# Moving the DVE-transposed top-row probability blocks into `top` by direct SBUF-to-SBUF DMAs, with the semaphore counts around that move

A Trainium2 kernel in raw Bass, reviewed for correctness before it was run.

## The reference

~~~python
import numpy as np
import jax
import jax.numpy as jnp
def _softmax(x, axis=-1):
    return jax.nn.softmax(x, axis=axis)
def _gelu(x):
    return jax.nn.gelu(x, approximate=True)
def _silu(x):
    return jax.nn.silu(x)
def _sigmoid(x):
    return jax.nn.sigmoid(x)
def _layernorm(x, axis=-1, eps=1e-05):
    m = jnp.mean(x, axis=axis, keepdims=True)
    v = jnp.var(x, axis=axis, keepdims=True)
    return (x - m) / jnp.sqrt(v + eps)
def _scatter_add(tgt, idx, src, axis=0):
    return tgt.at[idx].add(src)
def _segment_sum(src, seg, n):
    return jax.ops.segment_sum(src, seg, n)
kernel_name = 'mk_adaln_d1_jaxref_r8_9622e4'
def setup_inputs(seed: int=0):
    np.random.seed(seed)
    _w = jnp.asarray
    def _L0_attn_setup():
        import jax, jax.numpy as jnp
        import numpy as np
        HEADS, HEAD_SIZE, FREQS, MAX_PERIOD = (16, 64, 32, 1250)
        D_MODEL = 128
        NEG_INF = -1000000000.0
        def sinusoid_embedding(seq_len, frequencies, max_period):
            pos = np.arange(seq_len, dtype=np.float64)[:, None]
            idx = np.arange(frequencies)[None, :]
            inv_freq = max_period ** (-(idx // 2 * 2) / frequencies)
            angle = pos * inv_freq
            table = np.where(idx % 2 == 0, np.sin(angle), np.cos(angle))
            return table.astype(np.float32)
        def relative_causal(scores):
            L = scores.shape[-1]
            d = jnp.clip(jnp.arange(L)[:, None] - jnp.arange(L)[None, :], 0, L - 1)
            return jnp.take_along_axis(scores, d[None, None, :, :], axis=-1)
        key = jax.random.key(seed)
        ks = jax.random.split(key, 4)
        u = np.sqrt(3.0)
        inp = jax.random.normal(ks[0], (2, 256, D_MODEL), dtype=jnp.float32)
        qkv = jax.random.uniform(ks[1], (D_MODEL, 3, HEADS, HEAD_SIZE), jnp.float32, -u, u)
        q_bias = jnp.zeros((HEADS, HEAD_SIZE), jnp.float32)
        positional = jax.random.uniform(ks[2], (FREQS, HEADS, HEAD_SIZE), jnp.float32, -u, u)
        out_kernel = jax.random.uniform(ks[3], (HEADS * HEAD_SIZE, D_MODEL), jnp.float32, -u, u)
        out_bias = jnp.zeros((D_MODEL,), jnp.float32)
        return {'input': inp, 'qkv': qkv, 'q_bias': q_bias, 'positional': positional, 'out_kernel': out_kernel, 'out_bias': out_bias}
    _L0_attn_in = _L0_attn_setup()
    def _L0_ffn_setup():
        import jax, jax.numpy as jnp
        import numpy as np
        B, S, D, H, E = (8, 256, 128, 512, 16)
        key = jax.random.key(seed)
        ks = jax.random.split(key, 4)
        sd = 1.0 / np.sqrt(D).astype(np.float32)
        sh = 1.0 / np.sqrt(H).astype(np.float32)
        return {'x': jax.random.normal(ks[0], (B, S, D), jnp.float32), 'Wg': jax.random.normal(ks[1], (D, E), jnp.float32) * sd, 'bg': jnp.zeros((E,), jnp.float32), 'W1': jax.random.normal(ks[2], (E, D, H), jnp.float32) * sd, 'b1': jnp.zeros((E, H), jnp.float32), 'W2': jax.random.normal(ks[3], (E, H, D), jnp.float32) * sh, 'b2': jnp.zeros((E, D), jnp.float32)}
    _L0_ffn_in = _L0_ffn_setup()
    _L0_c = _w((lambda *s: np.random.randn(*s).astype(np.float32) * 0.05)(8, 128))
    _L0_wmod = _w((lambda *s: np.random.randn(*s).astype(np.float32) * 0.05)(128, 6 * 128) * 128 ** (-0.5))
    _d = {'L0_attn_input': _L0_attn_in['input'], 'L0_attn_qkv': _L0_attn_in['qkv'], 'L0_attn_q_bias': _L0_attn_in['q_bias'], 'L0_attn_positional': _L0_attn_in['positional'], 'L0_attn_out_kernel': _L0_attn_in['out_kernel'], 'L0_attn_out_bias': _L0_attn_in['out_bias'], 'L0_ffn_Wg': _L0_ffn_in['Wg'], 'L0_ffn_bg': _L0_ffn_in['bg'], 'L0_ffn_W1': _L0_ffn_in['W1'], 'L0_ffn_b1': _L0_ffn_in['b1'], 'L0_ffn_W2': _L0_ffn_in['W2'], 'L0_ffn_b2': _L0_ffn_in['b2'], 'L0_c': _L0_c, 'L0_wmod': _L0_wmod}
    _x0 = _d['L0_attn_input']
    _d['L0_attn_input'] = jax.random.normal(jax.random.fold_in(jax.random.key(seed), 1), (8, 512, 128), dtype=_x0.dtype)
    del _x0
    return _d
def reference(L0_attn_input, L0_attn_qkv, L0_attn_q_bias, L0_attn_positional, L0_attn_out_kernel, L0_attn_out_bias, L0_ffn_Wg, L0_ffn_bg, L0_ffn_W1, L0_ffn_b1, L0_ffn_W2, L0_ffn_b2, L0_c, L0_wmod):
    def _L0_attn_ref(input, qkv, q_bias, positional, out_kernel, out_bias):
        import jax, jax.numpy as jnp
        import numpy as np
        HEADS, HEAD_SIZE, FREQS, MAX_PERIOD = (16, 64, 32, 1250)
        D_MODEL = 128
        NEG_INF = -1000000000.0
        def sinusoid_embedding(seq_len, frequencies, max_period):
            pos = np.arange(seq_len, dtype=np.float64)[:, None]
            idx = np.arange(frequencies)[None, :]
            inv_freq = max_period ** (-(idx // 2 * 2) / frequencies)
            angle = pos * inv_freq
            table = np.where(idx % 2 == 0, np.sin(angle), np.cos(angle))
            return table.astype(np.float32)
        def relative_causal(scores):
            L = scores.shape[-1]
            d = jnp.clip(jnp.arange(L)[:, None] - jnp.arange(L)[None, :], 0, L - 1)
            return jnp.take_along_axis(scores, d[None, None, :, :], axis=-1)
        b, s, x = input.shape
        n, h = (HEADS, HEAD_SIZE)
        w = qkv * (3.0 * x * h * n) ** (-0.25)
        q, k, v = jnp.einsum('bsx,xAnh->Abnsh', input, w)
        q = q + q_bias[:, None, :]
        a = jnp.einsum('bnqh,bnkh->bnqk', q, k) * h ** (-0.5)
        sins = jnp.asarray(np.sqrt(2.0) * sinusoid_embedding(s, FREQS, MAX_PERIOD))
        emb = jnp.einsum('sf,fnh->nsh', sins, positional * FREQS ** (-0.5))
        pos_scores = jnp.einsum('bnqh,nvh->bnqv', q, emb) * h ** (-0.5)
        a = a + relative_causal(pos_scores)
        mask = jnp.tril(jnp.ones((s, s), dtype=bool))
        a = jax.nn.softmax(jnp.where(mask, a, NEG_INF), axis=-1)
        o = jnp.einsum('bnqk,bnkh->bqnh', a, v).reshape(b, s, n * h)
        fan_in, fan_out = out_kernel.shape
        out = o @ (out_kernel * (fan_in * fan_out) ** (-0.25)) + out_bias
        return out
    def _L0_ffn_ref(x, Wg, bg, W1, b1, W2, b2):
        import jax, jax.numpy as jnp
        import numpy as np
        B, S, D, H, E = (8, 256, 128, 512, 16)
        d = x.shape[-1]
        xf = x.reshape(-1, d)
        n_tok = xf.shape[0]
        n_exp = Wg.shape[1]
        cap = -(-n_tok // n_exp)
        score = jax.nn.softmax(xf @ Wg + bg, axis=-1)
        gate = jnp.max(score, axis=-1)
        idx = jnp.argmax(score, axis=-1)
        onehot = jax.nn.one_hot(idx, n_exp, dtype=jnp.int32)
        pos = jnp.sum((jnp.cumsum(onehot, axis=0) - 1) * onehot, axis=-1)
        keep = pos < cap
        safe_pos = jnp.where(keep, pos, cap - 1)
        buf = jnp.zeros((n_exp, cap, d), x.dtype).at[idx, safe_pos].add(jnp.where(keep[:, None], xf, 0.0))
        h = jax.nn.relu(jnp.einsum('ecd,edh->ech', buf, W1) + b1[:, None, :])
        y = jnp.einsum('ech,ehd->ecd', h, W2) + b2[:, None, :]
        out = y[idx, safe_pos] * gate[:, None]
        out = jnp.where(keep[:, None], out, 0.0)
        return out.reshape(x.shape)
    x = L0_attn_input
    mod = (_silu(L0_c) @ L0_wmod).reshape(L0_c.shape[0], 6, 1, -1)
    sa, ca, ga, sb, cb, gb = (mod[:, 0], mod[:, 1], mod[:, 2], mod[:, 3], mod[:, 4], mod[:, 5])
    ga = (2 * (ga >= 0) - 1) * jnp.maximum(jnp.abs(ga), 0.25)
    gb = (2 * (gb >= 0) - 1) * jnp.maximum(jnp.abs(gb), 0.25)
    h = _layernorm(x, axis=-1) * (1 + ca) + sa
    x = x + ga * _L0_attn_ref(h, L0_attn_qkv, L0_attn_q_bias, L0_attn_positional, L0_attn_out_kernel, L0_attn_out_bias)
    h = _layernorm(x, axis=-1) * (1 + cb) + sb
    x = x + gb * _L0_ffn_ref(h, L0_ffn_Wg, L0_ffn_bg, L0_ffn_W1, L0_ffn_b1, L0_ffn_W2, L0_ffn_b2)
    return x
_drawn_inputs = setup_inputs
def setup_inputs(seed=0):
    import zlib
    import numpy as np
    out = dict(_drawn_inputs(seed))
    spreads = {'L0_attn_q_bias': (0.0, 0.8),
     'L0_attn_out_bias': (0.0, 0.32),
     'L0_ffn_bg': (0.0, 0.466),
     'L0_ffn_b1': (0.0, 0.8),
     'L0_ffn_b2': (0.0, 0.8)}
    factors = {'L0_attn_positional': 8.0}
    for name, (base, spread) in spreads.items():
        noise = np.random.default_rng([zlib.crc32(name.encode()), seed]).standard_normal(out[name].shape)
        drawn = base * np.exp(spread * noise) if base else spread * noise
        out[name] = jnp.asarray(drawn.astype(out[name].dtype))
    for name, factor in factors.items():
        out[name] = (out[name] * factor).astype(out[name].dtype)
    return out
~~~

## The kernel before

This version passed the check below.

Parts that the change does not touch are left out, as marked.

~~~python
from contextlib import ExitStack
import numpy as np
import concourse.bass as bass
from concourse import mybir
F32 = mybir.dt.float32
F32R = mybir.dt.float32r
BF16 = mybir.dt.bfloat16
U32 = mybir.dt.uint32
ALU = mybir.AluOpType
ACT = mybir.ActivationFunctionType
AX = mybir.AxisListType
P = 128
B, S, D = 8, 512, 128
HEADS, HD, FREQS = 16, 64, 32
PAIRS = HEADS // 2
NJ = B * PAIRS
TILES = B * S // P
QT = S // P
E, FF = 16, 512
CAP = B * S // E
NB = FF // P
ST = CAP // P
EPS = 1e-5
C_QKV = (3.0 * D * HD * HEADS) ** -0.25
C_OUT = (HEADS * HD * D) ** -0.25
NEG = -1e30
BIG = 3e38
WP = 2 * P + P
RW = 3 * D + 1
NOWHERE = 8 * B * S
GW = [S, 384, 384]
NSLOT = 5
EARLY = 3
LAGGING = 5
GROUPS = [[(q, 0) for q in range(4)], [(q, 1) for q in range(1, 4)], [(2, 2), (3, 2), (3, 3)]]
QOFF = [0, 128, 384, 768]
ROFF = [None, 0, 384, 640]
TOP = QT - 1
PAIRED = [[(0, 0), (1, 0), (2, 0)], [(1, 1), (2, 1), (2, 2)]]
LOFF = [0, 384, 640]
QUAD = 32
PW = 1280
V_FIRST = [(0, 0), (0, 3), (0, 1), (0, 2)]
V_OF = [(0, 0, 3)] + [(0, 1, t) for t in range(4)] + [(1, 0, t) for t in range(3)]
WALL = 3 * P + 2 * FREQS
KLO = 1
XHAT_FIRST = [(2, 1), (2, 3), (2, 6), (3, 2)]
TURN = [0, 1, 2, 4]
ORDER = [3, 2, 1, 0]
def program(nc, x_d, xt_d, wall_d, wv_d, cols_d, wo_d, bo_d, wg_d, bg_d, w1_d, w2_d, b2_d, wmod_d,
            consts_d, ktab_d, iota_d, out_d):
    ctx = ExitStack()
    with ctx:
        def sb(name, shape, dt=F32):
            return ctx.enter_context(nc.sbuf_tensor(name, shape, dt))
        def sem(name):
            return ctx.enter_context(nc.semaphore(name))
# ... lines 58 to 116 left out
        qx = sb("qx", [P, 2, S])
        qhi = sb("qhi", [P, 2, S - P], F32R)
        qlo = sb("qlo", [P, 2, S - P], F32R)
        kx = sb("kx", [P, 2, P])
        khi = sb("khi", [P, 2, S], F32R)
        klo = sb("klo", [P, 2, S], F32R)
        v = sb("v", [P, 2, QT, S])
        srow = sb("srow", [P, 4, S])
        nmax = sb("nmax", [P, 2, 8])
        sums = sb("sums", [P, 2, 8])
        rsum = sb("rsum", [P, 2, 8])
        prob = sb("prob", [P, 2, 2, PW])
        pt = sb("pt", [P, 2, 2 * 3 * P])
        quads = [raw[:, 8 * NB * D:8 * NB * D + S], wmod[:, 0:4, :].rearrange("p a d -> p (a d)")]
        top = sb("top", [P, 3, S])
        ohi = sb("ohi", [P, S], F32R)
        olo = sb("olo", [P, S], F32R)
        w1 = raw[:, 0:8 * NB * D].rearrange("p (r n d) -> p r n d", r=8, n=NB)
        w2 = prob[:, :, :, :].rearrange("p a b w -> p (a b w)")[:, 0:8 * NB * D] \
            .rearrange("p (r n d) -> p r n d", r=8, n=NB)
        w1hi, w1lo = (t[:, :, :].rearrange("p a w -> p (a w)")[:, 0:2 * NB * P]
                      .rearrange("p (i n d) -> p i n d", i=2, n=NB) for t in (whi, wlo))
        xhi, xlo = (t[:, :, 0:CAP] for t in (hhi, hlo))
        b2 = v[:, 0, :, :].rearrange("p t s -> p (t s)").rearrange("p (e d) -> p e d", e=E)
        xf = x[:, :, :].rearrange("p t d -> p (t d)")
        slots = xf[:, 0:NSLOT * ST * RW].rearrange("p (a t w) -> p a t w", a=NSLOT, t=ST)
        hid = srow[:, :, :].rearrange("p k s -> p (k s)").rearrange("p (a n c) -> p a n c", a=2, n=NB)
        ye = [row[:, 0:2, 0:D], row[:, 2:4, 0:D], xh[:, 0:2, :], xh[:, 2:4, :]]
        iota = qx[:, :, :].rearrange("p h s -> p (h s)")[:, 0:EARLY * CAP]
        onehot = [v[:, 1, :, 0:CAP], wvhi[:, :].rearrange("p (q c) -> p q c", c=CAP),
                  wvlo[:, :].rearrange("p (q c) -> p q c", c=CAP)]
        h2hi, h2lo = (t[:, :].rearrange("p (t d) -> p t d", d=D) for t in (vhi, vlo))
        yidx = sb("yidx", [P, 4, ST], U32)
        bank = [ctx.enter_context(nc.psum_tensor(f"bank{i}", [P, 512], F32)) for i in range(8)]
        scb, trb, prb, otb, opb = bank[0:2], bank[2:4], bank[4:6], bank[6], bank[7]
        free = [*trb, *prb, *scb]
        xtb = prb[1]
        half_o = [otb, scb[1]]
        V_INTO = [opb, prb[1], trb[0], trb[1]]
        xbuf = nc.dram_tensor("xbuf", [E * CAP, RW], F32).ap()
        moved = nc.dram_tensor("moved", [2, P, S], F32).ap()
        mod_dram = nc.dram_tensor("mod_rows", [B, 3 * D], F32).ap()
        names = ("ident vd consts open small wall0 wall1 wall2 w_v ktab kxt wlq x0 x1 wmod wmodb misc b2 wo zero "
                 "e_silu silu wg_mm bias klt klp flp x0b xr va0 rs0 xn0 t_x0 hn0 vh0 ql0 whp modR xtl xtb bga scr csum wgc fhi flo whi wlo wlo_k mod_mm modT mev mrow modb gates "
                 "rst1 rs1 xn t_x hn vhi vlo hld wv qh ql kl kt wos ol x2t t_a t_s nmr "
                 "sc tt ex rc nm nt tq put got tr evA evB pv oe qp qe kp ke vp ve op "
                 "dch pch va1 va2 x2 rst2 rs2 xh h2a h2 lt le lg lge lm lex oh gate gg pre prx idx scat filled x2st "
                 "xlh iota oneh h2h h2l lim nml tok xl0 xl1 xl2 xl3 xl4 thr w0 w1 w2 w3 w4 w5 w6 w7 w1h w1l tx xt xl hm hr ym y yi ysc0 ysc1 ysc2 ysc3").split()
        s = {n: sem("s_" + n) for n in names}
        class Chain:
            def __init__(self, eng, semaphore):
                self.eng, self.sem, self.n = eng, semaphore, 0
            def __call__(self, ins):
                self.n += 1
                ins.then_inc(self.sem, 1)
                self.eng.wait_ge(self.sem, self.n)
        def wait(eng, name, value):
            if value > 0:
                eng.wait_ge(s[name], value)
        def waits(eng, *pairs):
            for name, value in pairs:
                wait(eng, name, value)
        def batches(turn):
            for b in range(B):
                turn(b, b == 0, b == B - 1)
        def q_cols(a0, a1, h):
            return (slice(None), slice(a0, a1), slice(h * P, h * P + HD))
        def q_raw(a0, a1, h):
            return (slice(None), slice(a0, a1), slice(h * HD, (h + 1) * HD))
        def g_of(tile, a0, a1):
            return tile[:, a0:a1, 0:2 * P].rearrange("p a (h c) -> p a h c", h=2)[:, :, :, HD:P]
        def g_mm(a0, a1):
            i = a0 // 4
            into = (scb[1] if a0 == 0 else trb[0], opb)[i]
            return into[:, (a0 - 4 * i) * P:(a1 - 4 * i) * P].rearrange("p (a h w) -> p a h w", h=2, w=HD)
        def b_mm(a0):
            return (prb[1] if a0 == 0 else otb)[HD:P, 480:496].rearrange("p (h a) -> p h a", h=2)
        def one(tile, b, *rest):
            return tile[(slice(None), bass.ds(b, 1)) + rest]
        lmax, esum, gate, emax, where, late, tmp1, tmp2 = (rsm[:, i, :] for i in range(8))
        def top_of(par, h):
            return top[:, 2 if h else par, :]
        def group_last(h, g):
            return top[:, 1 + h, :] if g == 0 else pt[:, h, ROFF[g]:ROFF[g] + GW[g]]
        def rows_last(h, k, c0, c1):
            return top[:, 1 + h, c0:c1] if k == 0 else pt[:, h, ROFF[k] + c0 - k * P:ROFF[k] + c1 - k * P]
# ... lines 203 to 206 left out
        def _(sp):
# ... lines 208 to 210 left out
            sp.dma_start(wall[:, 0:1, :], wall_d[:, 0:1, :]).then_inc(s["wall0"], 16)
            sp.dma_start(h2T[HD:P, :], ktab_d).then_inc(s["ktab"], 16)
            sp.dma_start(consts[:, 512:], consts_d[:, 128:]).then_inc(s["consts"], 16)
            for h in range(2):
                sp.dma_start(kx[HD:P, h, :], ktab_d[:, 0:P]).then_inc(s["kxt"], 16)
            sp.dma_start(wmod[:, 2:6, :], wmod_d.rearrange("p (a b) -> p a b", a=6)[:, 2:6, :]).then_inc(s["wmodb"], 16)
            sp.dma_start(wall[:, 1:4, :], wall_d[:, 1:4, :]).then_inc(s["wall1"], 16)
            sp.dma_start(wv, wv_d).then_inc(s["w_v"], 16)
            sp.dma_start(wall[:, 4:PAIRS, :], wall_d[:, 4:PAIRS, :]).then_inc(s["wall2"], 16)
            sp.dma_start(bo[:, :], bo_d.rearrange("(p a) -> p a", a=1)).then_inc(s["misc"], 16)
            sp.dma_start(wg[:, :], wg_d).then_inc(s["misc"], 16)
            sp.dma_start(bg[:, :], bg_d.rearrange("(a n) -> a n", a=1).to_broadcast([P, E])).then_inc(s["misc"], 16)
            sp.dma_start(x[:, QT:2 * QT, :], x_d[:, QT:2 * QT, :]).then_inc(s["x1"], 16)
            sp.dma_start(wo[:, :, :], wo_d).then_inc(s["wo"], 16)
            sp.dma_start(x[:, 2 * QT:TILES, :], x_d[:, 2 * QT:TILES, :]).then_inc(s["xr"], 16)
            out_v = out_d.rearrange("b (t p) d -> p b t d", p=P)
            def load_w1(e, slot):
                sp.dma_start(w1[:, slot, :, :], w1_d[e].rearrange("p (n d) -> p n d", n=NB))\
                    .then_inc(s[f"w{slot}"], 16)
            def load_w2(e, slot):
                sp.dma_start(w2[:, slot, :, :], w2_d[e])\
                    .then_inc(s[f"w{slot}"], 16)
            def rows(e):
                sp.dma_start(slots[:, e % NSLOT, :, :], xbuf.rearrange("(e t p) w -> e p t w", p=P, t=ST)[e])\
                    .then_inc(s[f"xl{e % NSLOT}"], 16)
            def rows_of(e):
                return xbuf.rearrange("(e t p) w -> e p t w", p=P, t=ST)[e]
            def early_rows(e):
                sp.dma_start(slots[:, e, :, 0:D], rows_of(e)[:, :, 0:D]).then_inc(s["xlh"], 16)
            def other_columns(e):
                sp.dma_start(slots[:, e, :, D:RW], rows_of(e)[:, :, D:RW]).then_inc(s[f"xl{e}"], 16)
            def xt_of(n):
                sp.dma_start(h2T[:, :], xt_d[:, n * S:(n + 1) * S]).then_inc(s["xtl"], 16)
            def store(b):
                p = b - 1
                sp.wait_ge(s["x2"], b)
                sp.dma_start(out_v[:, bass.ds(p, 1), :, :].rearrange("p a t d -> p (a t) d"),
                             row[:, :, D:2 * D]).then_inc(s["x2st"], 16)
            def move_quads(j, par, h):
                sp.wait_ge(s["tq"], 2 * j + h + 1)
                wait(sp, "got", 32 * j)
                sp.dma_start(moved[h], quads[h]).then_inc(s["put"], 16)
                sp.wait_ge(s["put"], 16 * (2 * j + h + 1))
                wait(sp, "pv", j - 1 + h)
                sp.dma_start(top_of(par, h).rearrange("p (i w) -> p i w", i=4),
                             moved[h].rearrange("(i k) (c w) -> (k c) i w", i=4, c=4)).then_inc(s["got"], 16)
            def open_rows(r0, r1):
                for r in range(r0, r1):
                    sp.dma_start(xbuf.rearrange("(p r) w -> p r w", p=P)[:, r:r + 1, :],
                                 fill[:, None, :]).then_inc(s["filled"], 16)
            def mod_rows():
                sp.wait_ge(s["gates"], 2)
                sp.dma_start(mod_dram, mrow[:, :, :].rearrange("p a d -> p (a d)")).then_inc(s["mrow"], 16)
            def mod_spread(n):
                sp.wait_ge(s["mrow"], 16)
                sp.dma_start(modb[:, n, :, :].rearrange("p a d -> p (a d)"),
                             mod_dram[n:n + 1, :].to_broadcast([P, 3 * D])).then_inc(s["modb"], 16)
            def weights_free():
                sp.wait_ge(s["flo"], 1)
                sp.wait_ge(s["flp"], 2)
                sp.wait_ge(s["wlo_k"], 2)
                sp.wait_ge(s["wlo"], 2)
                sp.wait_ge(s["wlq"], 4)
                sp.wait_ge(s["wv"], 3)
                sp.wait_ge(s["wg_mm"], 6)
                sp.wait_ge(s["vp"], 5)
            def between(b, a):
                if b == 0 and a in (2, 3, 4):
                    open_rows(4 * (a - 2), 4 * (a - 1))
                if (b, a) == (0, 5):
                    mod_rows()
                if (b, a) == (0, 6):
                    for n in range(4):
                        mod_spread(n)
                if (b, a) == (0, 7):
                    for n in range(4, B):
                        mod_spread(n)
                if b == 1 and a < 5:
                    open_rows(12 + 4 * a, 16 + 4 * a)
                if b > 0 and a == 1:
                    store(b)
                if b > 0 and a == 3:
                    sp.wait_ge(s["lt"], b)
                    xt_of(b)
                if (b, a) == (2, 0):
                    weights_free()
# ... lines 297 to 310 left out
            for e in range(EARLY):
                early_rows(e)
            sp.wait_ge(s["pv"], NJ)
            sp.dma_start(iota, iota_d.to_broadcast([P, EARLY * CAP])).then_inc(s["iota"], 16)
            for e in range(8):
# ... lines 316 to 334 left out
        def _(gp):
# ... lines 336 to 419 left out
            def scatter(b, tiles):
                waits(gp, ("filled", 16 * 32), ("gg", b), ("h2", b), ("thr", b), ("idx", b), ("x2st", 16 * b))
                for t in tiles:
                    gp.indirect_dma_start(out=xbuf, out_offset=bass.IndirectOffsetOnAxis(ap=sidx[:, t:t + 1], axis=0),
                                          in_=row[:, t, :], in_offset=None,
                                          bounds_check=last_row, oob_is_err=False).then_inc(s["scat"], 16)
# ... lines 426 to 428 left out
            def divide(j, par, h, *others):
                waits(gp, ("pch", 1), ("rc", 2 * j + h + 1), *others)
                for q in (TOP, 2, 1, 0):
                    part = prob[:, par, h, QOFF[q]:QOFF[q] + P * (q + 1)]
                    end = gp.tensor_scalar(part, part, rsum[:, par, 4 * h + q:4 * h + q + 1], 1.0,
                                           ALU.mult, ALU.mult)
                    if q == TOP:
                        end.then_inc(s["nt"], 1)
                end.then_inc(s["nm"], 1)
            def turn(b, first, last):
                for a in range(PAIRS):
# ... lines 440 to 502 left out
            def expert(e, r):
                gp.wait_ge(s["yi"], e + 1)
                for t in range(ST):
                    gp.wait_ge(s["y"], ST * e + t + 1)
                    gp.indirect_dma_start(out=out_d.rearrange("b s d -> (b s) d"),
                                          out_offset=bass.IndirectOffsetOnAxis(ap=yidx[:, r, t:t + 1], axis=0),
                                          in_=ye[r][:, t, :], in_offset=None,
                                          bounds_check=last_token, oob_is_err=False).then_inc(s[f"ysc{r}"], 16)
# ... lines 511 to 517 left out
        def _(act):
# ... lines 519 to 550 left out
            def normed(n):
                act.wait_ge(s["t_x"], n + 1)
                wait(act, "vlo", n)
                act.activation(hn[:, :], xtb[:, :], ACT.Identity, bias=modT[:, 0, bass.ds(n, 1)],
                               scale=modT[:, 1, bass.ds(n, 1)]).then_inc(s["hn"], 1)
            def high(n):
                act.wait_ge(s["hn"], n + 1)
                wait(act, "vp", 8 * n)
                wait(act, "hld", 2 * n)
                act.activation(vhi[:, :], hn[:, :], ACT.Copy).then_inc(s["vhi"], 1)
            def evac_k(j, h, source=prb[0]):
                act.wait_ge(s["kp"], j + 1)
                act.activation(khi[0:HD, h, :], source[h * HD:(h + 1) * HD, :], ACT.Copy, scale=C_QKV)
                act.activation(kx[0:HD, h, :], source[h * HD:(h + 1) * HD, 0:P], ACT.Copy, scale=C_QKV)\
                    .then_inc(s["ke"], 1)
            def high_q(j, h):
                act.wait_ge(s["qe"], 2 * j + h + 1)
                act.activation(qhi[:, h, :], qx[:, h, P:S], ACT.Copy).then_inc(s["qh"], 1)
            def evac_v(n, source, g, t, tiles=1):
                act.wait_ge(s["vp"], n)
                act.activation(v[:, g, t, :], source[:, :], ACT.Copy).then_inc(s["ve"], tiles)
            def high_wv():
                act.wait_ge(s["w_v"], 16)
# ... lines 574 to 588 left out
            def exps(j, par, k):
                h, q = k // QT, ORDER[k % QT]
                act.wait_ge(s["tt"], 8 * j + k + 1)
                act.activation(prob[:, par, h, QOFF[q]:QOFF[q] + P * (q + 1)], srow[:, k % 4, 0:P * (q + 1)],
                               ACT.Exp, bias=nmax[:, par, k:k + 1], scale=-1.0,
                               accum_out=sums[:, par, 4 * h + q:4 * h + q + 1]).then_inc(s["ex"], 1)
            def evac_pt(j, i):
                act.wait_ge(s["tr"], 4 * j + i + 1)
                h, g = divmod(i, 2)
                act.activation(pt[:, h, LOFF[g]:LOFF[g] + 3 * P], trb[i % 2][:, 0:3 * P], ACT.Copy)\
                    .then_inc(s["evB"], 1)
            def evac_last(i, source):
                act.wait_ge(s["tr"], 4 * (NJ - 1) + i + 1)
                h, g = divmod(i, 3)
                act.activation(group_last(h, g), source[:, 0:GW[g]], ACT.Copy)\
                    .then_inc(s["evB"], 1)
            def evac_o(j):
                act.wait_ge(s["pv"], j + 1)
                act.activation(ohi[:, :], otb[:, :], ACT.Copy, scale=C_QKV * C_OUT).then_inc(s["oe"], 1)
            def token_rows(b):
                act.wait_ge(s["t_a"], b)
                wait(act, "scat", 64 * (b - 1))
                act.activation(row[:, :, D:2 * D], xtb[:, :].rearrange("p (t d) -> p t d", t=QT), ACT.Copy)\
                    .then_inc(s["x2"], 1)
# ... lines 613 to 693 left out
            for i in range(2):
                half = slice(i * S // 2, (i + 1) * S // 2)
                high_w1(i, 16)
                act.wait_ge(s["pv"], NJ + i)
                act.activation(ohi[:, half], half_o[i][:, half], ACT.Copy, scale=C_QKV * C_OUT).then_inc(s["oe"], 1)
            token_rows(B)
            xhat_last()
# ... lines 701 to 721 left out
        def _(pe):
# ... lines 723 to 769 left out
            def first_products():
# ... lines 771 to 786 left out
                pe.wait_ge(s["vlo"], 1)
                k_of(whi, vlo[:, :], 2).then_inc(s["kp"], 1)
                q_of(0, whi, vlo[:, :], 2).then_inc(s["qp"], 1)
                q_of(1, whi, vlo[:, :], 2).then_inc(s["qp"], 1)
            first_products()
            pe.wait_ge(s["wmodb"], 16)
# ... lines 793 to 796 left out
            def project(out, a, cols, n, name):
# ... lines 798 to 803 left out
                last.then_inc(s[name], 1)
            def project_q(j, n, a, h, ve=0):
                if h == 0:
                    if j > 1:
# ... lines 808 to 810 left out
                else:
                    wait(pe, "ve", ve)
                project(prb[h][:, :], a, slice(h * P, (h + 1) * P), n, "qp")
            def project_k(j, n, a):
                pe.wait_ge(s["qe"], 2 * j + 1)
                project(prb[0][:, :], a, slice(2 * P, 3 * P), n, "kp")
            def project_v(out, g, t):
                cols, rows = slice(g * S, (g + 1) * S), slice(t * P, (t + 1) * P)
                for i, (h, w) in enumerate(((vhi, wvhi), (vhi, wvlo), (vlo, wvhi))):
                    last = pe.matmul(out[:, :], h[:, rows], w[:, cols], start=(i == 0), stop=(i == 2))
                last.then_inc(s["vp"], 1)
            def scores(j, k):
                h, q = k // QT, ORDER[k % QT]
# ... lines 824 to 827 left out
                if j == 0 and k == 4:
                    pe.wait_ge(s["klp"], 1)
                if k % QT == 0:
                    if k == 0 or j in (0, NJ - 1):
                        pe.wait_ge(s["kl"], 2 * j + h + 1)
                wait(pe, "tt", 8 * j + k - 1)
                out = scb[k % 2][:, 0:P * (q + 1)]
                if q == 0:
                    last = pe.matmul(out, qx[:, h, 0:P], kx[:, h, :], start=True, stop=True)
                else:
                    for i, (a, b) in enumerate(((qhi, khi), (qhi, klo), (qlo, khi))):
                        last = pe.matmul(out, a[:, h, (q - 1) * P:q * P], b[:, h, 0:P * (q + 1)],
                                         start=(i == 0), stop=(i == 2))
                last.then_inc(s["sc"], 1)
            def transpose_group(out, j, par, h, g, groups=PAIRED):
                if g == 0:
                    if (j, h) == (NJ - 1, 1):
                        pe.wait_ge(s["nml"], 1)
                    else:
                        pe.wait_ge(s["nm"], 2 * j + h + 1)
                if j == 0 and g < 2:
                    pe.wait_ge(s[("vd", "ve")[g]], 2 + 2 * g)
                for n, (q, k) in enumerate(groups[g]):
                    last = pe.transpose(out[:, n * P:(n + 1) * P],
                                        prob[:, par, h, QOFF[q] + k * P:QOFF[q] + (k + 1) * P], ident)
                last.then_inc(s["tr"], 1)
            def transposes(j, par, h, g):
                i = 2 * h + g
                if i >= 2:
                    pe.wait_ge(s["evB"], 4 * j + i - 1)
                transpose_group(trb[i % 2], j, par, h, g)
            def weighted(j, a, par, ve):
                pe.wait_ge(s["evB"], 4 * (j + 1))
                pe.wait_ge(s["ve"], ve)
                wait(pe, "ol", j)
                g, at = a // 4, a % 4 * P
                for k in range(TOP):
                    for h in range(2):
                        pe.matmul(otb[h * HD:(h + 1) * HD, k * P:TOP * P], v[:, g, k, at + h * HD:at + (h + 1) * HD],
                                  pt[:, h, LOFF[k]:LOFF[k] + (TOP - k) * P], start=(k == 0), stop=False)
                pe.wait_ge(s["got"], 32 * (j + 1))
                for k in range(QT):
                    for h in range(2):
                        last = pe.matmul(otb[h * HD:(h + 1) * HD, TOP * P:S].rearrange("p (i w) -> p i w", w=QUAD),
                                         v[:, g, k, at + h * HD:at + (h + 1) * HD],
                                         top_of(par, h).rearrange("p (i n w) -> p n i w", i=4, n=QT)[:, k, :, :],
                                         start=False, stop=(k == TOP))
                last.then_inc(s["pv"], 1)
            def project_out(j, a):
                pe.wait_ge(s["ol"], j + 1)
                for i, (w, o) in enumerate(((wohi, ohi), (wohi, olo), (wolo, ohi))):
                    last = pe.matmul(opb[:, :], w[:, a, :], o[:, :], start=(a == 0 and i == 0),
                                     stop=(a == PAIRS - 1 and i == 2))
                last.then_inc(s["op"], 1)
            def turn_a(b):
                pe.wait_ge(s["x2t"], b)
                for q in range(QT):
                    last = pe.transpose(xtb[:, q * P:(q + 1) * P], h2T[:, q * P:(q + 1) * P], ident)
                last.then_inc(s["t_a"], 1)
            def turn_a_halves():
                for i in range(2):
                    pe.wait_ge(s["x2t"], B + i)
                    for q in (2 * i, 2 * i + 1):
                        last = pe.transpose(trb[i][:, q * P:(q + 1) * P], h2T[:, q * P:(q + 1) * P], ident)
                    last.then_inc(s["t_s"], 1)
            def column_sums():
                pe.wait_ge(s["scr"], 4)
                pe.matmul(xtb[:, 0:2 * B * E], ones32, scaled, start=True, stop=True).then_inc(s["csum"], 1)
            def logits_t(b):
                pe.wait_ge(s["x2t"], b)
                pe.wait_ge(s["wgc"], 2)
                for q in range(QT):
                    last = pe.matmul(xtb[2 * E * q:2 * E * (q + 1), 0:P], wgc[:, b - 1, :], h2T[:, q * P:(q + 1) * P],
                                     start=True, stop=True)
                last.then_inc(s["lt"], 1)
            def turn_l(b):
                pe.wait_ge(s["le"], b)
                pe.transpose(xtb[:, 0:P], lT, ident).then_inc(s["lg"], 1)
            def logits_last():
                for q in range(QT):
                    last = pe.matmul(otb[:, q * E:(q + 1) * E], h2T[:, q * P:(q + 1) * P], wgc[:, B - 1, 0:E],
# ... lines 909 to 923 left out
            def first_step(k):
# ... lines 925 to 931 left out
                if k == 5:
                    pe.wait_ge(s["qe"], 2)
                if k == 7:
                    pe.wait_ge(s["modR"], 1)
# ... lines 936 to 945 left out
            def step(j, par, b, a, first, last):
# ... lines 947 to 950 left out
                for k in range(8):
# ... lines 952 to 968 left out
                    if before and k == 1 and not (last and V_OF[a][0]):
                        pe.wait_ge(s["qe"], 2 * j + 2)
                        if a == 5:
                            pe.wait_ge(s["vlo"], b + 2)
# ... lines 973 to 984 left out
                    if (a, k) == (3 if first else 2, 4) and not last:
                        pe.wait_ge(s["ve"], j + 4)
                        turn_x(b + 1)
                    if (a, k) in ((1, 5), (3, 7), (4, 4), (5, 4)) and not first:
                        pe.wait_ge(s["ve"], 8 * B if last and a >= 5 else j + 4)
                        (turn_a, None, logits_t, turn_l, places)[a - 1](b)
                    if (a, k) == (5, 4) and first:
                        pe.wait_ge(s["ve"], j + 4)
                        column_sums()
                    if k == 5 and after:
# ... lines 995 to 1020 left out
            project_out(NJ - 2, PAIRS - 2)
            pe.wait_ge(s["evA"], 3)
            pe.wait_ge(s["evB"], 4 * (NJ - 1) + 3)
            pe.wait_ge(s["ve"], NJ)
            pe.wait_ge(s["ol"], NJ - 1)
            for i in range(2):
                for k in range(2 * i + 2):
                    c0_, c1_ = max(k * P, i * S // 2), (i + 1) * S // 2
                    for h in range(2):
                        at = (PAIRS - 1) % 4 * P + h * HD
                        last = pe.matmul(half_o[i][h * HD:(h + 1) * HD, c0_:c1_],
                                         v[:, (PAIRS - 1) // 4, k, at:at + HD],
                                         rows_last(h, k, c0_, c1_),
                                         start=(k == 0), stop=(k == 2 * i + 1))
                last.then_inc(s["pv"], 1)
            for i in range(2):
                half = slice(i * S // 2, (i + 1) * S // 2)
# ... lines 1038 to 1098 left out
            def down(e, r):
                wait(pe, "y", ST * (e - 1))
                for t in range(ST):
                    if (e, t) == (E - 1, ST - 1):
# ... lines 1103 to 1127 left out
        def _(dve):
# ... lines 1129 to 1172 left out
                                            ALU.subtract, ALU.mult)
                end.then_inc(s[done], 1)
            first_stats(2, "x0b", "va0")
            first_stats(0, "x0", "va1")
            dve.wait_ge(s["e_silu"], 2)
            link(dve.reciprocal(silu[:, 2, :], silu[:, 1, :]))
            dve.tensor_tensor(silu[:, 3, :], silu[:, 2, :], smallT[:, 8:16], ALU.mult).then_inc(s["silu"], 1)
            def low_g(a0, a1, source, after, name):
                dve.wait_ge(s[source], after)
                dve.tensor_tensor(g_of(wlo, a0, a1), g_mm(a0, a1), g_of(whi, a0, a1), ALU.subtract)\
                    .then_inc(s[name], 1)
            first_xhat(2, "rs0", "xn0")
            first_xhat(0, "rs1", "xn")
            low_g(0, 1, "fhi", 3, "flo")
            dve.wait_ge(s["vh0"], 1)
            dve.tensor_scalar(hn[:, 2 * P:S], opb[:, 2 * P:S], modT[:, 1, 0:1], modT[:, 0, 0:1], ALU.mult, ALU.add)\
                .then_inc(s["hn0"], 1)
            dve.wait_ge(s["hn0"], 1)
            dve.tensor_tensor(vlo[:, 2 * P:S], hn[:, 2 * P:S], vhi[:, 2 * P:S], ALU.subtract)
            dve.wait_ge(s["vhi"], 1)
            dve.tensor_scalar(hn[:, 0:2 * P], prb[0][:, 0:2 * P], modT[:, 1, 0:1], modT[:, 0, 0:1], ALU.mult, ALU.add)\
                .then_inc(s["hn"], 1)
            dve.wait_ge(s["hn"], 1)
            dve.tensor_tensor(vlo[:, 0:2 * P], hn[:, 0:2 * P], vhi[:, 0:2 * P], ALU.subtract).then_inc(s["vlo"], 1)
            dve.wait_ge(s["kt"], 1)
            dve.tensor_tensor(klo[HD:P, 0, :], h2T[HD:P, :], khi[HD:P, 0, :], ALU.subtract).then_inc(s["klt"], 1)
            def late_columns():
                dve.wait_ge(s["mod_mm"], 2)
                dve.tensor_copy(modT[:, 2, :], trb[1][:, 0:B])
                dve.tensor_scalar(modT[:, 3, :], trb[1][:, B:2 * B], 1.0, None, ALU.add)
                dve.tensor_copy(modT[:, 4, :], trb[1][:, 2 * B:3 * B]).then_inc(s["modR"], 1)
            def scores(j, par, k):
                q = ORDER[k % QT]
                w = P * (q + 1)
                waits(dve, ("consts", 16), ("sc", 8 * j + k + 1), ("ex", 8 * j + k - 3))
                dve.tensor_tensor_reduce(out=srow[:, k % 4, 0:w], in0=scb[k % 2][:, 0:w], in1=mask[:, S - w:S],
                                         scale=-1.0, scalar=BIG, op0=ALU.add, op1=ALU.min,
                                         accum_out=nmax[:, par, k:k + 1]).then_inc(s["tt"], 1)
            def transpose_top(j, par, h):
                dve.wait_ge(s["nt"], 2 * j + h + 1)
                wait(dve, "put", 16 * (2 * j + h - 1))
                dve.transpose(quads[h].rearrange("p (c n w) -> p n c w", c=4, n=QT),
                              prob[:, par, h, QOFF[TOP]:PW].rearrange("p (n k c) -> p n c k", n=QT, c=4))\
                    .then_inc(s["tq"], 1)
            def evac_last(i, source):
                dve.wait_ge(s["tr"], 4 * (NJ - 1) + i + 1)
                h, g = divmod(i, 3)
                dve.tensor_copy(group_last(h, g), source[:, 0:GW[g]]).then_inc(s["evA"], 1)
            def recip(j, par, h):
                dve.wait_ge(s["ex"], 8 * j + 4 * h + 4)
                dve.reciprocal(rsum[:, par, 4 * h:4 * h + 4], sums[:, par, 4 * h:4 * h + 4]).then_inc(s["rc"], 1)
            def evac_q(j, a, h):
                dve.wait_ge(s["qp"], 2 * j + h + 1)
                dve.scalar_tensor_tensor(qx[:, h, :], prb[h][:, :], qbias[:, h, a:a + 1], qtab,
                                         ALU.add, ALU.mult).then_inc(s["qe"], 1)
            def low_k(j, h):
                source = opb if j == 0 else prb[0]
                dve.wait_ge(s["ke"], 2 * j + h + 1)
                dve.scalar_tensor_tensor(klo[0:HD, h, :], source[h * HD:(h + 1) * HD, :], C_QKV, khi[0:HD, h, :],
                                         ALU.mult, ALU.subtract).then_inc(s["kl"], 1)
            def low_o(j):
                dve.wait_ge(s["oe"], j + 1)
                dve.scalar_tensor_tensor(olo[:, :], otb[:, :], C_QKV * C_OUT, ohi[:, :], ALU.mult, ALU.subtract)\
                    .then_inc(s["ol"], 1)
            def low_o_half(i):
                half = slice(i * S // 2, (i + 1) * S // 2)
                dve.wait_ge(s["oe"], NJ + i)
                dve.scalar_tensor_tensor(olo[:, half], half_o[i][:, half], C_QKV * C_OUT, ohi[:, half],
                                         ALU.mult, ALU.subtract).then_inc(s["ol"], 1)
            def residual_half(i):
                half = slice(i * S // 2, (i + 1) * S // 2)
                dve.wait_ge(s["xtb"], B)
                dve.wait_ge(s["op"], NJ)
                dve.scalar_tensor_tensor(h2T[:, half], opb[:, half], modT[:, 4, B - 1:B], h2T[:, half],
                                         ALU.mult, ALU.add).then_inc(s["x2t"], 1)
            def residual(b):
                dve.wait_ge(s["gates"], 2)
                dve.wait_ge(s["xtb"], b)
                dve.wait_ge(s["op"], 8 * b)
                dve.scalar_tensor_tensor(h2T[:, :], opb[:, :], modT[:, 4, b - 1:b], h2T[:, :], ALU.mult, ALU.add)\
                    .then_inc(s["x2t"], 1)
# ... lines 1254 to 1277 left out
            def logits_out(b):
                dve.wait_ge(s["lt"], b)
                wait(dve, "lex", b - 1)
                dve.tensor_copy(lT, xtb[:, 0:P]).then_inc(s["le"], 1)
            def gating(b, source=xtb[:, 0:P], w=2 * E):
# ... lines 1283 to 1310 left out
            def token_numbers(b):
                wait(dve, "scat", 64 * (b - 1))
                dve.tensor_copy(row[:, :, 3 * D:RW], token[:, bass.ds((b - 1) * QT, QT)][:, :, None])\
                    .then_inc(s["thr"], 1)
# ... lines 1315 to 1475 left out
            def first_v(n, i):
                dve.wait_ge(s["vp"], n)
                g, t = V_FIRST[i]
                dve.tensor_copy(v[:, g, t, :], V_INTO[i][:, :]).then_inc(s["vd"], 1)
# ... lines 1480 to 1500 left out
            def divide_last():
                dve.wait_ge(s["rc"], 2 * NJ)
                for q in range(QT):
                    part = prob[:, 1, 1, QOFF[q]:QOFF[q] + P * (q + 1)]
# ... lines 1505 to 1527 left out
            def output(e, t0=0, t1=ST):
                r, width = e % 4, (t1 - t0) * P
                if t0 == 0:
                    wait(dve, f"ysc{r}", 32 * (e // 4))
                    if e == 0:
                        dve.wait_ge(s["scat"], 64 * B)
# ... lines 1534 to 1543 left out
            def bias_ahead():
                there = slots[:, (E - 1) % NSLOT, :, :]
                wait(dve, f"ysc{(E - 1) % 4}", 32 * ((E - 1) // 4))
                dve.tensor_copy(yidx[:, (E - 1) % 4, :], there[:, :, 3 * D]).then_inc(s["yi"], 1)
                link(dve.tensor_tensor(there[:, :, 0:D], there[:, :, 2 * D:3 * D],
# ... lines 1549 to 1617 left out
def kernel(**inputs):
# ... lines 1619 to 1624 left out
    for name, a in laid + [("consts", consts), ("ktab", ktab), ("iota", iota)]:
        a = np.ascontiguousarray(a)
        arrays[f"in_{name}"] = a
        args.append(nc.dram_tensor(f"in_{name}", a.shape, mybir.dt.from_np(a.dtype), kind="ExternalInput").ap())
    out = nc.dram_tensor("out_0", (B, S, D), F32, kind="ExternalOutput").ap()
# ... lines 1630 to 1633 left out
~~~

## The change

The last query tile's probabilities are transposed by the vector engine in 32x32 blocks into `quads[h]` and must then be spread over 128 key partitions in `top`. The earlier version bounced them through the DRAM buffer `moved`, with one DMA out and one rearranged DMA back. This version drops the bounce. For each query quadrant one DMA copies 32 partitions of 512 floats straight onto 128 partitions of 128 floats, and `got` alone reports completion to the vector and tensor engines.

~~~diff
--- before.py
+++ after.py
@@ -153,14 +153,13 @@
         xtb = prb[1]
         half_o = [otb, scb[1]]
         V_INTO = [opb, prb[1], trb[0], trb[1]]
         xbuf = nc.dram_tensor("xbuf", [E * CAP, RW], F32).ap()
-        moved = nc.dram_tensor("moved", [2, P, S], F32).ap()
         mod_dram = nc.dram_tensor("mod_rows", [B, 3 * D], F32).ap()
         names = ("ident vd consts open small wall0 wall1 wall2 w_v ktab kxt wlq x0 x1 wmod wmodb misc b2 wo zero "
                  "e_silu silu wg_mm bias klt klp flp x0b xr va0 rs0 xn0 t_x0 hn0 vh0 ql0 whp modR xtl xtb bga scr csum wgc fhi flo whi wlo wlo_k mod_mm modT mev mrow modb gates "
                  "rst1 rs1 xn t_x hn vhi vlo hld wv qh ql kl kt wos ol x2t t_a t_s nmr "
-                 "sc tt ex rc nm nt tq put got tr evA evB pv oe qp qe kp ke vp ve op "
+                 "sc tt ex rc nm nt tq got tr evA evB pv oe qp qe kp ke vp ve op "
                  "dch pch va1 va2 x2 rst2 rs2 xh h2a h2 lt le lg lge lm lex oh gate gg pre prx idx scat filled x2st "
                  "xlh iota oneh h2h h2l lim nml tok xl0 xl1 xl2 xl3 xl4 thr w0 w1 w2 w3 w4 w5 w6 w7 w1h w1l tx xt xl hm hr ym y yi ysc0 ysc1 ysc2 ysc3").split()
         s = {n: sem("s_" + n) for n in names}
         class Chain:
@@ -247,14 +246,12 @@
                 sp.dma_start(out_v[:, bass.ds(p, 1), :, :].rearrange("p a t d -> p (a t) d"),
                              row[:, :, D:2 * D]).then_inc(s["x2st"], 16)
             def move_quads(j, par, h):
                 sp.wait_ge(s["tq"], 2 * j + h + 1)
-                wait(sp, "got", 32 * j)
-                sp.dma_start(moved[h], quads[h]).then_inc(s["put"], 16)
-                sp.wait_ge(s["put"], 16 * (2 * j + h + 1))
                 wait(sp, "pv", j - 1 + h)
-                sp.dma_start(top_of(par, h).rearrange("p (i w) -> p i w", i=4),
-                             moved[h].rearrange("(i k) (c w) -> (k c) i w", i=4, c=4)).then_inc(s["got"], 16)
+                for i in range(4):
+                    sp.dma_start(top_of(par, h)[:, i * P:(i + 1) * P], quads[h][i * QUAD:(i + 1) * QUAD, :])\
+                        .then_inc(s["got"], 16)
             def open_rows(r0, r1):
                 for r in range(r0, r1):
                     sp.dma_start(xbuf.rearrange("(p r) w -> p r w", p=P)[:, r:r + 1, :],
                                  fill[:, None, :]).then_inc(s["filled"], 16)
@@ -864,9 +861,9 @@
                 for k in range(TOP):
                     for h in range(2):
                         pe.matmul(otb[h * HD:(h + 1) * HD, k * P:TOP * P], v[:, g, k, at + h * HD:at + (h + 1) * HD],
                                   pt[:, h, LOFF[k]:LOFF[k] + (TOP - k) * P], start=(k == 0), stop=False)
-                pe.wait_ge(s["got"], 32 * (j + 1))
+                pe.wait_ge(s["got"], 128 * (j + 1))
                 for k in range(QT):
                     for h in range(2):
                         last = pe.matmul(otb[h * HD:(h + 1) * HD, TOP * P:S].rearrange("p (i w) -> p i w", w=QUAD),
                                          v[:, g, k, at + h * HD:at + (h + 1) * HD],
@@ -1209,9 +1206,9 @@
                                          scale=-1.0, scalar=BIG, op0=ALU.add, op1=ALU.min,
                                          accum_out=nmax[:, par, k:k + 1]).then_inc(s["tt"], 1)
             def transpose_top(j, par, h):
                 dve.wait_ge(s["nt"], 2 * j + h + 1)
-                wait(dve, "put", 16 * (2 * j + h - 1))
+                wait(dve, "got", 64 * (2 * j + h - 1))
                 dve.transpose(quads[h].rearrange("p (c n w) -> p n c w", c=4, n=QT),
                               prob[:, par, h, QOFF[TOP]:PW].rearrange("p (n k c) -> p n c k", n=QT, c=4))\
                     .then_inc(s["tq"], 1)
             def evac_last(i, source):
~~~

## The check

The check is the build for the chip, then a run in the instruction-level simulator with its race detector on. The run must end, and the outputs must be finite and agree with the reference within bounds. The ways it can end:

A. it passes
B. a data race: two accesses to the same memory (SBUF, PSUM or DRAM) that nothing orders, a PSUM bank conflict among them
C. a semaphore race: a wait that different increments can meet, or an increment or clear that is not ordered with a wait and can change what the wait sees
D. deadlock or hang: instructions wait on each other for ever, whether the build finds the cycle, the simulator stops, or the run times out
E. NaN or inf turns up in an output or on the way
F. wrong values: finite, but they differ from the reference by more than the check allows
G. a read of memory that was never written or still holds another tile's data, or an access out of bounds
H. the build refuses the kernel: no space, an operand or instruction that the hardware rules do not allow, or a check of the builder such as low-precision accumulation
I. the chip stops the program with an error

## The review, before the run

**Semaphore `got`, the riskiest place.** Each `move_quads(j, par, h)` now issues four DMAs of +16, so 64 per head and 128 per `j`. The totals match `pe.wait_ge(s["got"], 128 * (j + 1))` and `wait(dve, "got", 64 * (2 * j + h - 1))`. The doubt is which increments can meet each wait.

The old code kept one move at a time on `put`, because SP waited for it at once. It also ran `wait(sp, "got", 32 * j)` before starting trip `j`. Both waits are gone. SP now waits only on `tq` and on `pv >= j - 1 + h`.

Take `j = 0`:
- Move (0,0) issues four DMAs after `tq >= 1`.
- Move (0,1) issues four more after `tq >= 2`, with `pv >= 0` skipped.
- `transpose_top(0, 1)` waits for `got >= 0`, which is also skipped.

Nothing makes (0,1) start after (0,0) has landed, so eight DMAs share one semaphore.

`transpose_top(1, 0)` then waits for `got >= 64`, meaning "move (0,0) has finished reading `quads[0]`". Three DMAs of (0,0) plus one of (0,1) also give 64. Partial engine completions mix in the same way. The vector engine could then overwrite `quads[0]` under a live DMA. The Trainium skill's "DMA: Bandwidth & Descriptors" says completion is not FIFO per issuing engine. It also says two in-flight DMAs on one semaphore can satisfy a wait meant for the first.

The same holds for every `j`. The (j-1,1) moves depend on `transpose_top(j-1, 1)`, which waited only for 64(2j-2), and on weighted(j-2), which waited for 128(j-1). That is the same count, and neither covers move (j-1,0).

The tensor engine has a similar hole. weighted(j-1) waits for 128j. Move (j,0) needs only `tq >= 2j+1` and `pv >= j-1`, so its increments can stand in for those of (j-1,1).

A tensor-engine order that placed weighted(j-1) before scores(j,3) would close both holes. That part of `step` is not shown. However, `top_of` gives head 0 two buffers by `par`, and SP waits only for `pv >= j-1`. This suggests move (j,0) is meant to overlap weighted(j-1).

In simulated time the moves probably finish in order, so values would be right. The ordering is still not proved.

**DMA shapes.** The destination `top_of(par, h)[:, i * P:(i + 1) * P]` is [128,128] and the source `quads[h][i * QUAD:(i + 1) * QUAD, :]` is [32,512]. Both hold 16384 elements. Every other visible plain `dma_start` whose two shapes can be read keeps them equal. A builder that demands equal shapes would refuse this one. If it splits the destination into (32, 4, 128), a later dim would step partitions, which that DMA page says mis-addresses in SBUF.

**Layout, if each side is walked in its own order.** Source order is (k, c, w) and destination order is (p, w), so p = 4k + c. The old pattern `"(i k) (c w) -> (k c) i w"` gives the same mapping. Safe.

**`top` reuse.** Head 0 alternates by `par` and waits for weighted(j-2). Head 1 waits for weighted(j-1). Both are unchanged and safe.

**Deadlock.** `transpose_top(j, 1)` needs (j-1,1) landed, which needs weighted(j-2). From the vector engine that work needs only earlier work, so no cycle is visible.

**First trips.** `wait` skips non-positive values, so -64 and 0 are harmless.

**Leftover names.** `put` and `moved` have no remaining visible use.

**Numerics and uninitialised reads.** The copy stays fp32. The transpose fills all 512 columns of all 128 partitions before `tq`, so each quadrant slice is fully written.

The least trust belongs to `wait(dve, "got", 64 * (2 * j + h - 1))`, because moves of both heads can be outstanding on the semaphore it counts. The unequal DMA shapes come second.

A 18%, B 8%, C 44%, D 2%, E 1%, F 5%, G 1%, H 20%, I 1%

Forecast: C

## The result

The version failed with a semaphore race.

~~~text
SemaphoreRace: DVE (I-11990) waits for semaphore $181 s_got >= 64, which can be met by SP (I-75) (incremented it to 16), SP (I-76) (incremented it to 32), SP (I-77) (incremented it to 48), SP (I-78) (incremented it to 64) and also by SP (I-80) (incremented it to 80), SP (I-81) (incremented it to 96), SP (I-82) (incremented it to 112), SP (I-83) (incremented it to 128): on hardware the wait may pass after either.
~~~

## The repair

A later version passed the same check. Against the failing version:

~~~diff
--- before.py
+++ after.py
@@ -152,19 +152,19 @@
         free = [*trb, *prb, *scb]
         xtb = prb[1]
         half_o = [otb, scb[1]]
         V_INTO = [opb, prb[1], trb[0], trb[1]]
         xbuf = nc.dram_tensor("xbuf", [E * CAP, RW], F32).ap()
         mod_dram = nc.dram_tensor("mod_rows", [B, 3 * D], F32).ap()
         names = ("ident vd consts open small wall0 wall1 wall2 w_v ktab kxt wlq x0 x1 wmod wmodb misc b2 wo zero "
                  "e_silu silu wg_mm bias klt klp flp x0b xr va0 rs0 xn0 t_x0 hn0 vh0 ql0 whp modR xtl xtb bga scr csum wgc fhi flo whi wlo wlo_k mod_mm modT mev mrow modb gates "
                  "rst1 rs1 xn t_x hn vhi vlo hld wv qh ql kl kt wos ol x2t t_a t_s nmr "
-                 "sc tt ex rc nm nt tq got tr evA evB pv oe qp qe kp ke vp ve op "
+                 "sc tt ex rc nm nt tq got0 got1 tr evA evB pv oe qp qe kp ke vp ve op "
                  "dch pch va1 va2 x2 rst2 rs2 xh h2a h2 lt le lg lge lm lex oh gate gg pre prx idx scat filled x2st "
                  "xlh iota oneh h2h h2l lim nml tok xl0 xl1 xl2 xl3 xl4 thr w0 w1 w2 w3 w4 w5 w6 w7 w1h w1l tx xt xl hm hr ym y yi ysc0 ysc1 ysc2 ysc3").split()
         s = {n: sem("s_" + n) for n in names}
         class Chain:
             def __init__(self, eng, semaphore):
                 self.eng, self.sem, self.n = eng, semaphore, 0
             def __call__(self, ins):
                 self.n += 1
                 ins.then_inc(self.sem, 1)
@@ -244,19 +244,19 @@
                 p = b - 1
                 sp.wait_ge(s["x2"], b)
                 sp.dma_start(out_v[:, bass.ds(p, 1), :, :].rearrange("p a t d -> p (a t) d"),
                              row[:, :, D:2 * D]).then_inc(s["x2st"], 16)
             def move_quads(j, par, h):
                 sp.wait_ge(s["tq"], 2 * j + h + 1)
                 wait(sp, "pv", j - 1 + h)
                 for i in range(4):
                     sp.dma_start(top_of(par, h)[:, i * P:(i + 1) * P], quads[h][i * QUAD:(i + 1) * QUAD, :])\
-                        .then_inc(s["got"], 16)
+                        .then_inc(s[f"got{h}"], 16)
             def open_rows(r0, r1):
                 for r in range(r0, r1):
                     sp.dma_start(xbuf.rearrange("(p r) w -> p r w", p=P)[:, r:r + 1, :],
                                  fill[:, None, :]).then_inc(s["filled"], 16)
             def mod_rows():
                 sp.wait_ge(s["gates"], 2)
                 sp.dma_start(mod_dram, mrow[:, :, :].rearrange("p a d -> p (a d)")).then_inc(s["mrow"], 16)
             def mod_spread(n):
                 sp.wait_ge(s["mrow"], 16)
@@ -856,19 +856,20 @@
             def weighted(j, a, par, ve):
                 pe.wait_ge(s["evB"], 4 * (j + 1))
                 pe.wait_ge(s["ve"], ve)
                 wait(pe, "ol", j)
                 g, at = a // 4, a % 4 * P
                 for k in range(TOP):
                     for h in range(2):
                         pe.matmul(otb[h * HD:(h + 1) * HD, k * P:TOP * P], v[:, g, k, at + h * HD:at + (h + 1) * HD],
                                   pt[:, h, LOFF[k]:LOFF[k] + (TOP - k) * P], start=(k == 0), stop=False)
-                pe.wait_ge(s["got"], 128 * (j + 1))
+                pe.wait_ge(s["got0"], 64 * (j + 1))
+                pe.wait_ge(s["got1"], 64 * (j + 1))
                 for k in range(QT):
                     for h in range(2):
                         last = pe.matmul(otb[h * HD:(h + 1) * HD, TOP * P:S].rearrange("p (i w) -> p i w", w=QUAD),
                                          v[:, g, k, at + h * HD:at + (h + 1) * HD],
                                          top_of(par, h).rearrange("p (i n w) -> p n i w", i=4, n=QT)[:, k, :, :],
                                          start=False, stop=(k == TOP))
                 last.then_inc(s["pv"], 1)
             def project_out(j, a):
                 pe.wait_ge(s["ol"], j + 1)
@@ -1201,19 +1202,19 @@
             def scores(j, par, k):
                 q = ORDER[k % QT]
                 w = P * (q + 1)
                 waits(dve, ("consts", 16), ("sc", 8 * j + k + 1), ("ex", 8 * j + k - 3))
                 dve.tensor_tensor_reduce(out=srow[:, k % 4, 0:w], in0=scb[k % 2][:, 0:w], in1=mask[:, S - w:S],
                                          scale=-1.0, scalar=BIG, op0=ALU.add, op1=ALU.min,
                                          accum_out=nmax[:, par, k:k + 1]).then_inc(s["tt"], 1)
             def transpose_top(j, par, h):
                 dve.wait_ge(s["nt"], 2 * j + h + 1)
-                wait(dve, "got", 64 * (2 * j + h - 1))
+                wait(dve, f"got{h}", 64 * j)
                 dve.transpose(quads[h].rearrange("p (c n w) -> p n c w", c=4, n=QT),
                               prob[:, par, h, QOFF[TOP]:PW].rearrange("p (n k c) -> p n c k", n=QT, c=4))\
                     .then_inc(s["tq"], 1)
             def evac_last(i, source):
                 dve.wait_ge(s["tr"], 4 * (NJ - 1) + i + 1)
                 h, g = divmod(i, 3)
                 dve.tensor_copy(group_last(h, g), source[:, 0:GW[g]]).then_inc(s["evA"], 1)
             def recip(j, par, h):
                 dve.wait_ge(s["ex"], 8 * j + 4 * h + 4)
~~~

## Why

**The fault.** The change lets eight DMAs be outstanding on `got` and then waits for a count that only four of them were meant to make. `move_quads` issues four DMAs per head, each `.then_inc(s["got"], 16)`, so 64 per head and 128 per trip `j`.

The same edit removed both lines that kept moves apart. One was `wait(sp, "got", 32 * j)`. The other was `sp.wait_ge(s["put"], 16 * (2 * j + h + 1))`, which made SP finish the read of `quads[h]` before going on. In the older version the visible waits on `got` were for whole pairs, 32 per trip. SP held the next pair back until the last had landed, so no such wait could be met early.

**How the message comes about.** The vector engine's wait on `got` is `wait(dve, "got", 64 * (2 * j + h - 1))`. It equals 64 only for `2 * j + h = 2`, that is `transpose_top(1, 0)`. That wait is meant to say that move (0,0) has finished reading `quads[0]`.

Counting from zero in order of `j` and `h`, increments to 16, 32, 48 and 64 are move (0,0), and those to 80, 96, 112 and 128 are move (0,1). These are the two sets the tool names. Before move (0,1), SP waits only for `tq >= 2`, because `wait(sp, "pv", j - 1 + h)` asks for 0 and is skipped. The one number missing between I-78 and I-80 fits that single wait.

Reaching `tq >= 2` takes `transpose_top(0, 1)`, whose own wait on `got` is for 0 and is skipped. So move (0,1) may start while move (0,0) is in flight, and its increments can stand in for the missing ones.

**The repair.** Four changes belong together: the two names `got0 got1`, `.then_inc(s[f"got{h}"], 16)`, `wait(dve, f"got{h}", 64 * j)` and the two waits in `weighted`. The cure is real and does not just silence the check:

- Move (j,h) needs `tq >= 2 * j + h + 1`, which `transpose_top(j, h)` supplies.
- `transpose_top(j, h)` first waits for `got{h} >= 64 * j`, so every earlier move of that head has landed.
- At most one move per head is therefore outstanding on its semaphore, and each wait asks for the full four DMAs. Increments of the four may mix among themselves without harm, since no partial count is waited for.

The waits `got0 >= 64 * (j + 1)` and `got1 >= 64 * (j + 1)` are unambiguous for the same reason. Move (j+1,h) cannot exist before its head's semaphore has reached that value.

The DMA shapes, [128,128] from [32,512], are unrelated. The passing version keeps that line. The mapping, the `pv` wait and the removal of `moved` are also unchanged.

**Not settled.** The failing run reports only the vector engine's wait. By the visible lines, move (j+1,0) could also be outstanding when `weighted(j)` waits for `128 * (j + 1)`, but the order inside `step` is left out, so whether that wait raced too is open. Restoring a wait on SP between moves, with one shared `got`, might also have passed (not run).

## On a chip

It could do harm: the Trainium skill's "DMA: Bandwidth & Descriptors" reports stale data on trn2 when two in-flight DMAs shared one semaphore, because the later one's early engine completions filled the count. Here the vector engine could overwrite `quads[0]` while move (0,0) still reads it, giving wrong probabilities in `top`. How often the timing would allow that is not shown by any run.

## The review in hindsight

The review chose C and named the very wait the tool reported. The deciding step was asking which increments can meet each wait instead of stopping at matching totals: "Nothing makes (0,1) start after (0,0) has landed, so eight DMAs share one semaphore." It reached that by listing the deleted waits and evaluating the remaining ones at `j = 0`, where both the `pv` wait and the `got` wait vanish. It then carried the value 64 to `transpose_top(1, 0)`.

It also stated correctly what hidden code might close the hole, namely `weighted(j-1)` placed before `scores(j, 3)`, and used the two `par` buffers of `top_of` to judge that unlikely.

The 20% on H rested on unequal DMA shapes. The later passing version keeps that DMA, so the build accepts it. The printed code gave no rule either way, so the doubt was fair. The tensor engine's hole it described is plausible but was not reported by the run.

## What to carry to other kernels

When a change removes a wait between DMA issues or merges two semaphores into one, matching totals are not enough. For each wait, list every increment that can be outstanding at that moment and ask whether a later DMA's share could fill an earlier one's. Evaluate the first trips with numbers, since waits for zero disappear there. With one semaphore per reused buffer, check that the next group of DMAs on it can only be issued after a wait for the full previous count, and that each wait asks for a whole group.
